# Rescheduling of the attention pipeline (score and ring banks, row-maximum steps, PV lag) and of the rope, router and rank prologue

A Trainium2 kernel in raw Bass, reviewed for correctness before it was run.

## The reference

~~~python
import numpy as np
import jax
import jax.numpy as jnp
def _softmax(x, axis=-1):
    return jax.nn.softmax(x, axis=axis)
def _gelu(x):
    return jax.nn.gelu(x, approximate=True)
def _silu(x):
    return jax.nn.silu(x)
def _sigmoid(x):
    return jax.nn.sigmoid(x)
def _layernorm(x, axis=-1, eps=1e-05):
    m = jnp.mean(x, axis=axis, keepdims=True)
    v = jnp.var(x, axis=axis, keepdims=True)
    return (x - m) / jnp.sqrt(v + eps)
def _scatter_add(tgt, idx, src, axis=0):
    return tgt.at[idx].add(src)
def _segment_sum(src, seg, n):
    return jax.ops.segment_sum(src, seg, n)
kernel_name = 'mk_prb_d1_jaxref_r8_cda484'
def setup_inputs(seed: int=0):
    np.random.seed(seed)
    _w = jnp.asarray
    def _L0_attn_setup():
        import math
        import jax, jax.numpy as jnp
        import numpy as np
        DIM = 128
        N_HEADS = 16
        HEAD_DIM = DIM // N_HEADS
        MAX_SEQ_LEN = 512
        ROPE_BASE = 10000.0
        def _rope_tables(seq_len):
            inv_freq = 1.0 / ROPE_BASE ** (jnp.arange(0, HEAD_DIM, 2, dtype=jnp.float32) / HEAD_DIM)
            t = jnp.arange(seq_len, dtype=jnp.float32)
            freqs = jnp.outer(t, inv_freq)
            return (jnp.cos(freqs), jnp.sin(freqs))
        def _rotate_half(x):
            x1 = x[..., 0::2]
            x2 = x[..., 1::2]
            return jnp.stack([-x2, x1], axis=-1).reshape(x.shape)
        def _apply_rope(xq, xk, cos, sin):
            cos = jnp.repeat(cos, 2, axis=-1)[None, None]
            sin = jnp.repeat(sin, 2, axis=-1)[None, None]
            xq_out = xq * cos + _rotate_half(xq) * sin
            xk_out = xk * cos + _rotate_half(xk) * sin
            return (xq_out, xk_out)
        key = jax.random.key(seed)
        kx, kq, kk, kv, ko = jax.random.split(key, 5)
        B, S = (1, 512)
        x = jax.random.normal(kx, (B, S, DIM), dtype=jnp.float32)
        scale = 0.02
        Wq = jax.random.normal(kq, (DIM, DIM), dtype=jnp.float32) * scale
        Wk = jax.random.normal(kk, (DIM, DIM), dtype=jnp.float32) * scale
        Wv = jax.random.normal(kv, (DIM, DIM), dtype=jnp.float32) * scale
        Wo = jax.random.normal(ko, (DIM, DIM), dtype=jnp.float32) * scale
        return {'x': x, 'Wq': Wq, 'Wk': Wk, 'Wv': Wv, 'Wo': Wo}
    _L0_attn_in = _L0_attn_setup()
    def _L0_ffn_setup():
        import jax, jax.numpy as jnp
        import numpy as np
        B, S, H = (2, 256, 128)
        E, F, K = (64, 64, 8)
        G, TG = (8, 4)
        SCALE = 2.5
        F_SH = 64
        def _gate(x, gate_w, gate_bias):
            scores = jax.nn.sigmoid(x @ gate_w.T)
            sc = scores + gate_bias[None, :]
            T = x.shape[0]
            group_scores = jax.lax.top_k(sc.reshape(T, G, E // G), 2)[0].sum(-1)
            _, gidx = jax.lax.top_k(group_scores, TG)
            gmask = jnp.zeros((T, G), sc.dtype).at[jnp.arange(T)[:, None], gidx].set(1.0)
            smask = jnp.repeat(gmask, E // G, axis=1)
            masked = jnp.where(smask > 0, sc, -jnp.inf)
            _, tidx = jax.lax.top_k(masked, K)
            tw = jnp.take_along_axis(scores, tidx, axis=1)
            tw = tw / (tw.sum(-1, keepdims=True) + 1e-20)
            return (tidx, tw * SCALE)
        key = jax.random.key(seed)
        ks = jax.random.split(key, 9)
        def w(k, shape, fan_in):
            return jax.random.normal(k, shape, jnp.float32) / np.float32(np.sqrt(fan_in))
        return {'hidden_states': jax.random.normal(ks[0], (B, S, H), jnp.float32), 'gate_w': w(ks[1], (E, H), H), 'gate_bias': jax.random.normal(ks[2], (E,), jnp.float32) * 0.01, 'We_gate': w(ks[3], (E, H, F), H), 'We_up': w(ks[4], (E, H, F), H), 'We_down': w(ks[5], (E, F, H), F), 'Ws_gate': w(ks[6], (H, F_SH), H), 'Ws_up': w(ks[7], (H, F_SH), H), 'Ws_down': w(ks[8], (F_SH, H), F_SH)}
    _L0_ffn_in = _L0_ffn_setup()
    _d = {'L0_attn_x': _L0_attn_in['x'], 'L0_attn_Wq': _L0_attn_in['Wq'], 'L0_attn_Wk': _L0_attn_in['Wk'], 'L0_attn_Wv': _L0_attn_in['Wv'], 'L0_attn_Wo': _L0_attn_in['Wo'], 'L0_ffn_gate_w': _L0_ffn_in['gate_w'], 'L0_ffn_gate_bias': _L0_ffn_in['gate_bias'], 'L0_ffn_We_gate': _L0_ffn_in['We_gate'], 'L0_ffn_We_up': _L0_ffn_in['We_up'], 'L0_ffn_We_down': _L0_ffn_in['We_down'], 'L0_ffn_Ws_gate': _L0_ffn_in['Ws_gate'], 'L0_ffn_Ws_up': _L0_ffn_in['Ws_up'], 'L0_ffn_Ws_down': _L0_ffn_in['Ws_down']}
    _x0 = _d['L0_attn_x']
    _d['L0_attn_x'] = jax.random.normal(jax.random.fold_in(jax.random.key(seed), 1), (1, 2048, 128), dtype=_x0.dtype)
    del _x0
    return _d
def reference(L0_attn_x, L0_attn_Wq, L0_attn_Wk, L0_attn_Wv, L0_attn_Wo, L0_ffn_gate_w, L0_ffn_gate_bias, L0_ffn_We_gate, L0_ffn_We_up, L0_ffn_We_down, L0_ffn_Ws_gate, L0_ffn_Ws_up, L0_ffn_Ws_down):
    def _L0_attn_ref(x, Wq, Wk, Wv, Wo):
        import math
        import jax, jax.numpy as jnp
        import numpy as np
        DIM = 128
        N_HEADS = 16
        HEAD_DIM = DIM // N_HEADS
        MAX_SEQ_LEN = 512
        ROPE_BASE = 10000.0
        def _rope_tables(seq_len):
            inv_freq = 1.0 / ROPE_BASE ** (jnp.arange(0, HEAD_DIM, 2, dtype=jnp.float32) / HEAD_DIM)
            t = jnp.arange(seq_len, dtype=jnp.float32)
            freqs = jnp.outer(t, inv_freq)
            return (jnp.cos(freqs), jnp.sin(freqs))
        def _rotate_half(x):
            x1 = x[..., 0::2]
            x2 = x[..., 1::2]
            return jnp.stack([-x2, x1], axis=-1).reshape(x.shape)
        def _apply_rope(xq, xk, cos, sin):
            cos = jnp.repeat(cos, 2, axis=-1)[None, None]
            sin = jnp.repeat(sin, 2, axis=-1)[None, None]
            xq_out = xq * cos + _rotate_half(xq) * sin
            xk_out = xk * cos + _rotate_half(xk) * sin
            return (xq_out, xk_out)
        B, S, _ = x.shape
        q = (x @ Wq.T).reshape(B, S, N_HEADS, HEAD_DIM).transpose(0, 2, 1, 3)
        k = (x @ Wk.T).reshape(B, S, N_HEADS, HEAD_DIM).transpose(0, 2, 1, 3)
        v = (x @ Wv.T).reshape(B, S, N_HEADS, HEAD_DIM).transpose(0, 2, 1, 3)
        cos, sin = _rope_tables(S)
        q, k = _apply_rope(q, k, cos, sin)
        scores = jnp.einsum('bhqd,bhkd->bhqk', q, k) / math.sqrt(HEAD_DIM)
        mask = jnp.triu(jnp.full((S, S), -jnp.inf, dtype=scores.dtype), k=1)
        scores = scores + mask[None, None]
        probs = jax.nn.softmax(scores, axis=-1)
        out = jnp.einsum('bhqk,bhkd->bhqd', probs, v)
        out = out.transpose(0, 2, 1, 3).reshape(B, S, DIM)
        return out @ Wo.T
    def _L0_ffn_ref(hidden_states, gate_w, gate_bias, We_gate, We_up, We_down, Ws_gate, Ws_up, Ws_down):
        import jax, jax.numpy as jnp
        import numpy as np
        B, S, H = (2, 256, 128)
        E, F, K = (64, 64, 8)
        G, TG = (8, 4)
        SCALE = 2.5
        F_SH = 64
        def _gate(x, gate_w, gate_bias):
            scores = jax.nn.sigmoid(x @ gate_w.T)
            sc = scores + gate_bias[None, :]
            T = x.shape[0]
            group_scores = jax.lax.top_k(sc.reshape(T, G, E // G), 2)[0].sum(-1)
            _, gidx = jax.lax.top_k(group_scores, TG)
            gmask = jnp.zeros((T, G), sc.dtype).at[jnp.arange(T)[:, None], gidx].set(1.0)
            smask = jnp.repeat(gmask, E // G, axis=1)
            masked = jnp.where(smask > 0, sc, -jnp.inf)
            _, tidx = jax.lax.top_k(masked, K)
            tw = jnp.take_along_axis(scores, tidx, axis=1)
            tw = tw / (tw.sum(-1, keepdims=True) + 1e-20)
            return (tidx, tw * SCALE)
        b, s, h = hidden_states.shape
        x = hidden_states.reshape(-1, h).astype(jnp.float32)
        tidx, tw = _gate(x, gate_w, gate_bias)
        T = x.shape[0]
        w_dense = jnp.zeros((T, E), tw.dtype).at[jnp.arange(T)[:, None], tidx].add(tw)
        def body(acc, ws):
            wg, wu, wdn, cw = ws
            hmid = jax.nn.silu(x @ wg) * (x @ wu)
            return (acc + cw[:, None] * (hmid @ wdn), None)
        y, _ = jax.lax.scan(body, jnp.zeros_like(x), (We_gate, We_up, We_down, w_dense.T))
        y = y.reshape(b, s, h)
        shared = jax.nn.silu(hidden_states @ Ws_gate) * (hidden_states @ Ws_up) @ Ws_down
        return y + shared
    x = L0_attn_x
    xn = _layernorm(x, axis=-1)
    x = x + _L0_attn_ref(xn, L0_attn_Wq, L0_attn_Wk, L0_attn_Wv, L0_attn_Wo) + _L0_ffn_ref(xn, L0_ffn_gate_w, L0_ffn_gate_bias, L0_ffn_We_gate, L0_ffn_We_up, L0_ffn_We_down, L0_ffn_Ws_gate, L0_ffn_Ws_up, L0_ffn_Ws_down)
    return x
_drawn_inputs = setup_inputs
def setup_inputs(seed=0):
    import zlib
    import numpy as np
    out = dict(_drawn_inputs(seed))
    spreads = {}
    factors = {'L0_attn_Wq': 8.0, 'L0_attn_Wk': 8.0, 'L0_attn_Wv': 8.0, 'L0_attn_Wo': 8.0}
    for name, (base, spread) in spreads.items():
        noise = np.random.default_rng([zlib.crc32(name.encode()), seed]).standard_normal(out[name].shape)
        drawn = base * np.exp(spread * noise) if base else spread * noise
        out[name] = jnp.asarray(drawn.astype(out[name].dtype))
    for name, factor in factors.items():
        out[name] = (out[name] * factor).astype(out[name].dtype)
    return out
~~~

## The kernel before

This version passed the check below.

Parts that the change does not touch are left out, as marked.

~~~python
from contextlib import ExitStack
import numpy as np
import concourse.bass as bass
from concourse import mybir
ALU = mybir.AluOpType
ACT = mybir.ActivationFunctionType
AX = mybir.AxisListType
F32 = mybir.dt.float32
BF16 = mybir.dt.bfloat16
I32 = mybir.dt.int32
P = 128
T = 2048
NT = T // P
H, DH = 16, 8
HG = 4
NG = H // HG
CH = 512
NC = T // CH
E, F, K = 64, 64, 8
G, TG = 8, 4
ROUTE_SCALE = 2.5
EPS = 1e-5
SLOT_TILES = 192
XT_TILES = SLOT_TILES + NT
ZFILLS, EARLY_ZFILLS = 16, 7
WGAP = 4
WLOADS = 8
GATHERS = 6
FB = 4
FSTEPS = XT_TILES // FB
UNROLL = 4
HALF = 64
PRODUCTS = 6
SHIFT_ROW = PRODUCTS * DH
Q_PART = [0, 0, 1, 1, 0, 2]
K_PART = [0, 1, 0, 1, 2, 0]
NEG = -1e30
LOW, MARK = -3e38, 3.3e38
ORDER = [list(range(NC))] * (NG - 1) + [list(range(NC))[::-1]]
CHUNKS = [(g, c) for g in range(NG) for c in ORDER[g]]
SIZE = [HG * HG * (c + 1) for _, c in CHUNKS]
END = [sum(SIZE[:m + 1]) for m in range(len(SIZE))]
UNITS_G = END[NC - 1]
QUADS_G = UNITS_G // HG
TILES = [4 * c + r for c in ORDER[-1] for r in range(4)]
LAG = 2
MARGIN = 10
SUM_FROM, SUM_TO = 6, 290
WEIGH_FROM = 222
PROBS = 16
RING = [4, 5, 7]
SPARE = FB * (UNROLL - 1)
RING = [4, 5, 7]
CONST = ["ident", "rot", "ltri", "mask_q", "mask_k", "tri", "kid"]
CONST_W = [P, P, P, P, P, G * G, 2]
CONST_AT = {n: sum(CONST_W[:i]) for i, n in enumerate(CONST)}
def unit_of(u):
    m = next(m for m in range(len(END)) if u < END[m])
    g, c = CHUNKS[m]
    j, hh = divmod(u - END[m] + SIZE[m], HG)
    return m, g, c, hh, j, max(0, j - 4 * c) * P
def block_of(k):
    m = next(m for m in range(len(END)) if k < END[m])
    g, c = CHUNKS[m]
    r, rest = divmod(k - END[m] + SIZE[m], HG * (c + 1))
    hh, kb = divmod(rest, c + 1)
    return m, g, c, hh, r, kb, (CH if kb < c else P * (r + 1))
def blocks_before(u):
    due = [(END[m] - SIZE[m] - MARGIN, END[m]) for m in range(len(END))]
    best = 0.0
    for ua, ba in due:
        for ub, bb in due:
            if ua <= u <= ub:
                best = max(best, ba if ua == ub else ba + (bb - ba) * (u - ua) / (ub - ua))
    if u >= due[-1][0]:
        best = END[-1]
    return int(best + 0.999)
def plan():
    steps, pending = [], []
    nb, half = 0, UNITS_G * NG // 2
    quads = []
    parts = [(i, j) for i in TILES for j in range(K + 1)]
    def block():
        nonlocal nb
        steps.append(("block", nb))
        nb += 1
        if nb in END:
            steps.append(("max_done", END.index(nb)))
            pending.append([3, ("shift", END.index(nb))])
        tick()
    def tick():
        for p in pending:
            p[0] -= 1
        while pending and pending[0][0] <= 0:
            steps.append(pending.pop(0)[1])
    def quad():
        v = quads.pop(0)
        steps.append(("pv", v))
        if HG * (v + 1) in END:
            m = END.index(HG * (v + 1))
            steps.append(("o_copy", m))
            if m % NC == NC - 1 and m + 1 < len(END):
                steps.append(("values", m // NC + 1))
            pending.append([4, ("norm", m)])
            if m // NC == NG - 1:
                pending.append([8, ("project", m)])
                pending.append([12, ("emit", m)])
    while nb < blocks_before(0):
        block()
    steps.append(("values", 0))
    for u in range(END[-1]):
        if u == half:
            while quads:
                quad()
            while pending:
                tick()
            steps.append(("experts", 0))
        steps.append(("unit", u))
        tick()
        if u < UNITS_G and u % (UNITS_G // NT) == 0:
            steps.append(("match", u // (UNITS_G // NT)))
        if WEIGH_FROM <= u < WEIGH_FROM + 4 * NT and u % 4 == 0:
            steps.append(("weigh", (u - WEIGH_FROM) // 4))
        if (u + 1) % UNITS_G == 0 and u // UNITS_G + 2 < NG:
            steps.append(("load", u // UNITS_G + 2))
        while nb < blocks_before(u + 1):
            block()
        if u % HG == HG - 1:
            quads.append(u // HG)
        if quads and (u - LAG) % HG == HG - 1:
            quad()
        gone = (u - half - SUM_FROM) / (SUM_TO - SUM_FROM)
        while parts and gone * len(TILES) * (K + 1) > len(TILES) * (K + 1) - len(parts):
            steps.append(("combine", parts.pop(0)))
    assert not parts and nb == END[-1]
    while quads:
        quad()
    while pending:
        tick()
    return steps
def wait(eng, semaphore, value):
    if not (isinstance(value, int) and value <= 0):
        eng.wait_ge(semaphore, value)
def build(nc, x, wq, wk, wv, wo, gate_w, gate_bias, we_gate, we_up, we_down, ws_gate, ws_up, ws_down,
# ... lines 145 to 147 left out
    q_rows = nc.dram_tensor("q_rows", (H, HALF, T), BF16, kind="Internal").ap()
    k_rows = nc.dram_tensor("k_rows", (H, HALF, T), BF16, kind="Internal").ap()
    x_slots = nc.dram_tensor("x_slots", ((XT_TILES + SPARE) * P, P), F32, kind="Internal").ap()
    y_slots = nc.dram_tensor("y_slots", ((XT_TILES + SPARE) * P, P), F32, kind="Internal").ap()
    owner_d = nc.dram_tensor("owner_d", (2 * P,), I32, kind="Internal").ap()
    with ExitStack() as ctx:
        def sb(name, shape, dt=F32):
            return ctx.enter_context(nc.sbuf_tensor(name, shape, dt))
        def sem(name):
            return ctx.enter_context(nc.semaphore(name))
        ps = ctx.enter_context(nc.psum_tensor("ps", [P, 8, 512], F32))
        O_BANK = 6
# ... lines 160 to 193 left out
        wraw = arena[:, 3 * T:3 * T + 5 * P]
        wT = arena[:, 3 * T + 5 * P:3 * T + 10 * P + E]
        ring = probs[:, :, :].rearrange("p b n -> p (b n)")
        biased, running, chosen = (ring[:, 1024 * n:1024 * n + 1024] for n in range(3))
        gt, eq = ring[:, 3072:4096], ring[:, 4096:5120]
        bias_b = ring[:, 5632:5696]
        top2, grank, gkeep = (ring[:, 7744 + P * n:7744 + P * n + P] for n in range(3))
        rope_p = [[w_gu[:, 1024 * b + 512 * n:1024 * b + 512 * n + 512] for n in range(2)] for b in range(2)]
        rope_t = [w_gu[:, 2048:2560], w_gu[:, 2560:3072], w_gu[:, 7168:7680], ring[:, 6464:6976]]
        attn_f = attn[:, :, :].rearrange("p i d -> p (i d)")
        part_at = [w_gu[:, 3072:3840], w_gu[:, 3840:4608], ring[:, 5696:6464], ring[:, 6976:7744],
                   attn_f[:, 0:768], attn_f[:, 768:1536]]
        parts = [[a[:, 256 * n:256 * n + 256].bitcast(BF16) for n in range(3)] for a in part_at]
        PARTS = len(parts)
        score = w_gu[:, 4608:5632]
        slot, onehot, kept_score = arena[:, 4096:5120], arena[:, 5120:5632], arena[:, 5760:6784]
        product = [arena[:, a:a + 512].rearrange("p (k e) -> p k e", k=K) for a in (5120, 6784, 7296, 7808)]
        match = [arena[:, 256 * i:256 * i + 256].bitcast(BF16).rearrange("p (k e) -> p k e", k=K) for i in range(NT)]
        level = [ring[:, 3072 + a:3072 + a + n] for a, n in (
            (0, 512), (512, 512), (1024, 256), (1280, 256), (1536, 256), (1792, 256),
            (2048, 128), (2176, 128), (2304, 128), (2432, 128))]
        best = w_gu[:, 0:128].rearrange("p (i k) -> p i k", k=K)
        slot8 = arena[:, 5632:5760].rearrange("p (i k) -> p i k", k=K)
        chosenb = w_gu[:, 256:768].bitcast(BF16)
# ... lines 218 to 260 left out
        STEPS = plan()
# ... lines 262 to 269 left out
        def wait_ring(eng, s):
            for a in range(len(RING)):
                wait(eng, s_free[a], (taken[s] + len(RING) - 1 - a) // len(RING))
        def expert_steps(eng, fstep):
            for first in (0, UNROLL):
# ... lines 275 to 292 left out
        def _(sp):
# ... lines 294 to 320 left out
            for b in range(PARTS):
                sp.wait_ge(s_prt[b], 16 * PRODUCTS * len(range(b, 2 * NC, PARTS)))
            sp.wait_ge(s_qzero, 2)
            def load_group(g):
                for hh in range(HG):
                    r0 = HALF * (hh % 2)
                    for dst, rows, at in ((qs, q_rows, (HG * (g % 2) + hh) * T),
                                          (ks, k_rows, (HG // 2 * (g % 2) + hh // 2) * T)):
                        sp.dma_start(dst[r0:r0 + HALF, at:at + T], rows[HG * g + hh]).then_inc(s_grp[g % 2], 16)
            load_group(0)
            load_group(1)
# ... lines 332 to 369 left out
            def fstep(first, b):
                if at := stage(first, b, 0):
                    off, place = at
                    wait(sp, s_fxt, first + (off - (UNROLL - 1)))
                    sp.dma_start(x_in[place].rearrange("p (r d) -> p r d", r=FB),
                                 x_slots[bass.ds(FB * P * first + FB * P * off, FB * P), :].rearrange(
# ... lines 376 to 380 left out
        def _(pool):
            q3 = qs[:, :].rearrange("p (b m o n) -> p b m o n", b=2, m=HG // 2, o=2)
            for o in range(2):
                r0 = HALF * (1 - o)
                wait(pool, s_qzero, o)
                pool.memset(q3[r0:r0 + HALF, :, :, o, :], 0.0).then_inc(s_qzero, 1)
            pool.wait_ge(s_qzero, 2)
# ... lines 388 to 406 left out
            for n in range(ZFILLS - EARLY_ZFILLS):
                wait(pool, s_zrest[n % 2], 16 * (n // 2))
                zero_slots(pool, EARLY_ZFILLS + n).then_inc(s_zrest[n % 2], 16)
            pool.wait_ge(s_xn, NT)
            pool.wait_ge(s_idx, 1)
            pool.wait_ge(s_zfill, 16 * EARLY_ZFILLS)
            for b in range(2):
                pool.wait_ge(s_zrest[b], 16 * len(range(b, ZFILLS - EARLY_ZFILLS, 2)))
            pool.wait_ge(s_ready, 1)
            pool.wait_ge(s_kept, 1)
            for b in range(PARTS):
                pool.wait_ge(s_prt[b], 16 * PRODUCTS * len(range(b, 2 * NC, PARTS)))
            w_gu3 = w_gu[:, :].rearrange("p (e f) -> p e f", e=E + 1)
            for w_s, at in ((ws_gate, 0), (ws_up, F)):
# ... lines 421 to 428 left out
            for i in range(NT):
                pool.wait_ge(s_match, i + 1)
                wait(pool, s_weigh, i - len(product) + 1)
                nc.gpsimd.tensor_tensor(product[i % len(product)], match[i], kept_score.rearrange(
                    "p (i e) -> p i e", e=E)[:, i:i + 1, :].broadcast_to([P, K, E]), ALU.mult).then_inc(s_prod, 1)
            pool.wait_ge(s_weigh, NT)
            pool.dma_start(w_dn[:, E * P:], ws_down).then_inc(s_wdn[0], 16)
            for n in range(WLOADS):
                e0, e1 = E // WLOADS * n, E // WLOADS * (n + 1)
                wait(pool, s_wdn[n % 2], 16 * (n // 2 + (n % 2 == 0)))
                pool.dma_start(w_dn[:, P * e0:P * e1].rearrange("f (e d) -> f e d", e=e1 - e0),
                               we_down[e0:e1].rearrange("e f d -> f e d")).then_inc(s_wdn[n % 2], 16)
# ... lines 441 to 452 left out
            for a, i in enumerate(TILES):
                wait(pool, s_comb, a - GATHERS + 1)
                for j in range(K):
                    pool.indirect_dma_start(gathered[a % GATHERS][:, j, :], None, y_slots[0:XT_TILES * P, :],
# ... lines 457 to 459 left out
        def _(act):
            act.wait_ge(s_cb, 5)
            act.wait_ge(s_var, 1)
            nc.scalar.activation(std[:, 0, :], mv[:, :, 1], ACT.Sqrt, bias=epsc[:, 0:1]).then_inc(s_std, 1)
            act.wait_ge(s_wt, 1)
            nc.scalar.copy(wT[:, 0:256], ps[:, 0, 0:256]).then_inc(s_wtc, 1)
            act.wait_ge(s_wt, 2)
            nc.scalar.copy(wT[:, 256:512], ps[:, 1, 0:256]).then_inc(s_wtc, 1)
            act.wait_ge(s_wt, 3)
            nc.scalar.copy(wT[:, 512:704], ps[:, 2, 0:192]).then_inc(s_wtc, 1)
            nc.scalar.copy(woT[:, :], ps[:, 2, 256:384]).then_inc(s_wtc, 1)
            for c in range(NC):
                act.wait_ge(s_xt, c + 1)
                nc.scalar.copy(xnT[:, CH * c:CH * c + CH], ps[:, 3 + c, :]).then_inc(s_xtc, 1)
            for b in range(2):
                act.wait_ge(s_lg, b + 1)
                nc.scalar.activation(score[:, 512 * b:512 * b + 512], ps[:, b, :], ACT.Sigmoid).then_inc(s_sig, 1)
            for n in range(2 * NC + 1):
                if n < 2 * NC:
                    act.wait_ge(s_rope, n + 1)
                    if n >= PARTS:
                        act.wait_ge(s_prt[n % PARTS], 16 * PRODUCTS * (n // PARTS))
                    nc.scalar.copy(parts[n % PARTS][0], rope_t[n % 2]).then_inc(s_hi, 1)
                if n >= 1:
                    act.wait_ge(s_r1, n)
                    nc.scalar.copy(parts[(n - 1) % PARTS][1], rope_t[2 + (n - 1) % 2]).then_inc(s_mid, 1)
            for c in range(NC):
                act.wait_ge(s_v, c + 1)
                nc.scalar.copy(v_all[:, 4 * c:4 * c + 4, :].rearrange("p i d -> p (i d)"), ps[:, 7 - c % 2, :]
                               ).then_inc(s_vc, 1)
            act.wait_ge(s_v, NC)
            nc.scalar.copy(kept_score, score).then_inc(s_kept, 1)
            act.wait_ge(s_ready, 1)
            act.wait_ge(s_vset, 2)
            def step(s):
                kind, n = s
                if kind == "unit":
                    w = CH - unit_of(n)[-1]
                    act.wait_ge(s_sc, n + 1)
                    wait(act, s_pv, (n - PROBS) // HG + 1)
                    if n == UNITS_G * NG // 2 + 5120 // CH:
                        for b in range(2):
                            act.wait_ge(s_fout[b], 16 * (FSTEPS // 2))
                    nc.scalar.activation(probs[:, n % PROBS, 0:w], ps[:, n % 4, 0:w], ACT.Exp,
                                         scale=float(DH) ** -0.5).then_inc(s_exp, 1)
                elif kind == "values":
                    wait(act, s_pv, QUADS_G * n)
                    nc.scalar.copy(v_g[:, :, :, 0:DH], v_all[:, :, HG * DH * n:HG * DH * (n + 1)].rearrange(
                        "p i (h d) -> p i h d", h=HG)).then_inc(s_vg, 1)
                elif kind == "o_copy":
                    act.wait_ge(s_pv, END[n] // HG)
                    wait(act, s_ot, n)
                    nc.scalar.copy(o_sb[:, :], ps[:, O_BANK, :]).then_inc(s_ocp, 1)
                elif kind == "project":
                    act.wait_ge(s_at, n % NC + 1)
                    wait(act, s_pr, n % NC)
                    bank = ring_place(s)[0]
                    nc.scalar.copy(a_T, ps[:, bank, :]).then_inc(ring_sem(bank), 1)
                elif kind == "experts":
                    experts()
            def experts():
                def fstep(first, b):
                    if at := stage(first, b, 0):
                        off, place = at
                        act.wait_ge(s_fxt, first + (off + 1))
                        wait(act, s_fgu, first + (off - 1))
                        nc.scalar.copy(x_T[place % 2], ps[:, place % 2, :]).then_inc(s_fxc, 1)
                    if at := stage(first, b, 1):
                        off, place = at
                        act.wait_ge(s_fgu, first + (off + 1))
                        wait(act, s_fh, first + (off - 1))
                        gate = ps[:, 2 + place % 2, :].rearrange("p (r f) -> p r f", r=FB)[:, :, 0:F]
                        nc.scalar.activation(gated[place % 2].rearrange("p (r f) -> p r f", r=FB), gate, ACT.Silu
                                             ).then_inc(s_fe, 1)
                    if at := stage(first, b, 2):
                        off, place = at
                        act.wait_ge(s_fht, first + (off + 1))
                        wait(act, s_fy, first + (off - 1))
                        for o in range(2):
                            nc.scalar.copy(h_T[place % 2][:, 2 * P * o:2 * P * o + 2 * P],
                                           ps[F * o:F * o + F, 4 + place % 2, 0:2 * P]).then_inc(s_fhc, 1)
                expert_steps(act, fstep)
            for s in STEPS:
                step(s)
        @block.vector
        def _(dve):
            chain = [0]
            summed = [0]
            def link(ins, later=False):
                chain[0] = chain[0] + 1
                ins.then_inc(s_dv, 1)
                if not later:
                    dve.wait_ge(s_dv, chain[0])
            V = nc.vector
            V.memset(zrow[:, :], 0.0).then_inc(s_zset, 1)
            V.memset(onesb[:, :], 1.0).then_inc(s_zset, 1)
            V.memset(epsc[:, :], EPS).then_inc(s_cb, 1)
            V.memset(owner[:, :], E * P).then_inc(s_cb, 1)
# ... lines 558 to 569 left out
            V.tensor_copy(ltrib[:, :], c_("ltri")).then_inc(s_cb, 1)
            V.memset(nmb[:, :, :], 0.0).then_inc(s_cb, 1)
            dve.wait_ge(s_std, 1)
            link(V.reciprocal(std[:, 1, :], std[:, 0, :]))
            for i in range(NT):
                V.tensor_scalar(xn[:, i, :], acc[:, i, :], mv[:, i, 0:1], std[:, 1, i:i + 1],
                                ALU.subtract, ALU.mult).then_inc(s_xn, 1)
            dve.wait_ge(s_cs, 32)
            for n in range(2 * NC):
                c, b = n % NC, 2 + 2 * (n % 2)
                t0, t1 = rope_p[n % 2]
                dve.wait_ge(s_rp, n + 1)
                wait(dve, s_rope, n - 1)
                V.tensor_tensor(t0, ps[:, b, :], cos_s[:, CH * c:CH * c + CH], ALU.mult)
                link(V.tensor_tensor(t1, ps[:, b + 1, :], sin_s[:, CH * c:CH * c + CH], ALU.mult))
# ... lines 585 to 588 left out
            def ie(a, n=E):
                return a.rearrange("p (i e) -> p i e", e=n)
            dve.wait_ge(s_sig, 2)
            dve.wait_ge(s_bias, 16)
            link(V.tensor_tensor(ie(biased), ie(score), bias_b.rearrange("p (a e) -> p a e", a=1)
# ... lines 594 to 624 left out
            link(V.tensor_tensor(ie(running, 8), ie(running, 8), low8, ALU.add))
            for i in range(NT):
                last = V.max(best[:, i, :], ie(running)[:, i, :])
            link(last)
            for i in range(NT):
                last = V.match_replace(ie(chosen)[:, i, :], best[:, i, :], ie(running)[:, i, :], MARK)
            link(last)
            link(V.tensor_scalar(chosen, chosen, 3.2e38, None, ALU.is_ge))
            V.tensor_copy(chosenb, chosen).then_inc(s_chosen, 1)
            dve.wait_ge(s_rank, 3)
            link(V.tensor_scalar(ntile_i, ps[:, 7, 0:E], float(P - 1), None, ALU.add))
            link(V.tensor_scalar(ntile_i, ntile_i, 7, None, ALU.logical_shift_right))
            link(V.tensor_copy(ntile, ntile_i))
            link(V.tensor_tensor_scan(tend, ones64[:, :], ntile, 0.0, ALU.mult, ALU.add))
            link(V.tensor_tensor(tbase, tend, ntile, ALU.subtract))
            link(V.tensor_scalar(tbase, tbase, float(P), 1.0, ALU.mult, ALU.add))
            base16 = tbase.rearrange("p (a e) -> p a e", a=1).broadcast_to([P, NT // 2, E])
            for b in range(2):
                last = V.tensor_tensor(ie(slot)[:, 8 * b:8 * b + 8, :], ps[:, b, :].rearrange("p (i e) -> p i e", e=E),
                                       base16, ALU.add)
            link(last)
            link(V.tensor_tensor(slot, slot, chosen, ALU.mult))
            for i in range(NT):
                last = V.max(slot8[:, i, :], ie(slot)[:, i, :])
            link(last)
            V.tensor_scalar(idx[:, :, :], slot8, -1.0, None, ALU.add).then_inc(s_idx, 1)
            for col in range(2):
                V.tensor_scalar(onehot[:, E * col:E * col + E], tend, c_("kid")[:, col:col + 1], None, ALU.is_le)
# ... lines 653 to 658 left out
            def step(s):
                kind, n = s
                if kind == "block":
                    m, _, _, hh, r, kb, w = block_of(n)
                    dve.wait_ge(s_m, n + 1)
                    bank = ring_place(s)[0]
                    V.tensor_reduce(mp[:, m % 2, HG * r + hh, kb:kb + 1], ps[:, bank, 0:w], AX.X, ALU.max
                                    ).then_inc(ring_sem(bank), 1)
                elif kind == "max_done":
                    c = CHUNKS[n][1]
                    wait_ring(dve, s)
                    link(V.tensor_reduce(nm[:, :], mp[:, n % 2, :, 0:c + 1], AX.X, ALU.max, negate=True))
                    wait(dve, s_nmt, n)
                    link(V.tensor_copy(nmb[:, :, 0], nm[:, :]))
                    link(V.tensor_tensor(nmr[:, 0, :], nm[:, :], nmb[:, :, 0], ALU.subtract))
                    link(V.tensor_copy(nmb[:, :, 1], nmr[:, 0, :]))
                    V.tensor_tensor(nmb[:, :, 2], nmr[:, 0, :], nmb[:, :, 1], ALU.subtract).then_inc(s_nmb, 1)
                elif kind == "match":
                    V.tensor_tensor(match[n], ie(slot)[:, n:n + 1, :].broadcast_to([P, K, E]),
                                    slot8[:, n, :].rearrange("p (k a) -> p k a", a=1).broadcast_to([P, K, E]),
                                    ALU.is_equal).then_inc(s_match, 1)
                elif kind == "weigh":
                    dve.wait_ge(s_prod, n + 1)
                    V.tensor_reduce(pos_w[:, n, :], product[n % len(product)], AX.X, ALU.add).then_inc(s_weigh, 1)
                elif kind == "shift":
                    dve.wait_ge(s_nmt, n + 1)
                    wait(dve, s_shr[n % 2], 64 * (n // 2))
                    bank = ring_place(s)[0]
                    V.tensor_copy(shiftT[:, n % 2, :], ps[0:3 * HG, bank, 0:CH // 2].bitcast(BF16)
# ... lines 688 to 699 left out
                elif kind == "combine":
# ... lines 701 to 705 left out
                    else:
                        if j == 1:
                            dve.wait_ge(s_gat[a % GATHERS], 16 * K * (a // GATHERS + 1))
                        dve.wait_ge(s_dv, summed[0])
                        ins = V.scalar_tensor_tensor(acc[:, i, :], gathered[a % GATHERS][:, j - 1, :],
                                                     pos_w[:, i, j - 1:j], acc[:, i, :], ALU.mult, ALU.add)
                        if j < K:
                            link(ins, later=True)
                        else:
                            ins.then_inc(s_comb, 1)
                    summed[0] = chain[0]
                elif kind == "emit":
                    c = CHUNKS[n][1]
                    dve.wait_ge(s_pr, n % NC + 1)
                    dve.wait_ge(s_comb, 4 * (n % NC + 1))
                    wait(dve, s_out, 16 * (n % NC))
                    bank = ring_place(s)[0]
                    V.tensor_tensor(o_out, ps[:, bank, :], acc[:, 4 * c:4 * c + 4, :].rearrange(
# ... lines 724 to 733 left out
            def experts():
                def fstep(first, b):
                    if at := stage(first, b, 1):
                        off, place = at
                        dve.wait_ge(s_fe, first + (off + 1))
                        wait(dve, s_fht, first + (off - 1))
                        up = ps[:, 2 + place % 2, :].rearrange("p (r f) -> p r f", r=FB)[:, :, F:2 * F]
                        V.tensor_tensor(h_sb[place % 2].rearrange("p (r f) -> p r f", r=FB), up,
                                        gated[place % 2].rearrange("p (r f) -> p r f", r=FB), ALU.mult
                                        ).then_inc(s_fh, 1)
                    if at := stage(first, b, 3):
                        off, place = at
                        dve.wait_ge(s_fy, first + (off + 1))
                        wait(dve, s_fout[place % 2], 8 * first + 16 * (off // 2))
                        V.tensor_copy(y_sb[place % 2], ps[:, 6 + place % 2, :]).then_inc(s_fyc, 1)
                expert_steps(dve, fstep)
# ... lines 750 to 752 left out
        def _(pe):
# ... lines 754 to 757 left out
            for n in range(2):
                pe.matmul(ps[:, n, 0:2 * P], wraw[:, n * P:n * P + P], turned, start=True, stop=True).then_inc(s_wt, 1)
            pe.transpose(ps[:, 2, 0:P], wraw[:, 2 * P:3 * P], ident)
            pe.transpose(ps[:, 2, P:P + E], wraw[0:E, 4 * P:5 * P], ident[0:E, 0:E])
            pe.transpose(ps[:, 2, 2 * P:3 * P], wraw[:, 3 * P:4 * P], ident).then_inc(s_wt, 1)
            for i in range(NT):
                pe.wait_ge(s_xn, i + 1)
                last = pe.transpose(ps[:, 3 + i // 4, P * (i % 4):P * (i % 4) + P], xn[:, i, :], ident)
                if i % 4 == 3:
                    last.then_inc(s_xt, 1)
            pe.wait_ge(s_wtc, 4)
            for i in range(NT):
                pe.wait_ge(s_xtc, i // 4 + 1)
                last = pe.matmul(ps[:, i // 8, E * (i % 8):E * (i % 8) + E], xnT[:, P * i:P * i + P],
                                 wT[:, 5 * P:5 * P + E], start=True, stop=True)
                if i % 8 == 7:
                    last.then_inc(s_lg, 1)
            def rope(n):
                z, c = 2 * P * (1 - n // NC), n % NC
                if n >= 2:
                    pe.wait_ge(s_rope, n - 1)
                b = 2 + 2 * (n % 2)
                pe.matmul(ps[:, b, :], wT[:, z:z + P], xnT[:, CH * c:CH * c + CH], start=True, stop=True)
                pe.matmul(ps[:, b + 1, :], wT[:, z + P:z + 2 * P], xnT[:, CH * c:CH * c + CH], start=True, stop=True
                          ).then_inc(s_rp, 1)
            for n in range(2 * NC):
                rope(n)
            for c in range(NC):
                if c >= 2:
                    pe.wait_ge(s_vc, c - 1)
                for r in range(4):
                    i = 4 * c + r
                    last = pe.matmul(ps[:, 7 - c % 2, P * r:P * r + P], xnT[:, P * i:P * i + P],
                                     wT[:, 4 * P:5 * P], start=True, stop=True)
                last.then_inc(s_v, 1)
            pe.wait_ge(s_chosen, 1)
            pe.wait_ge(s_cb, 5)
            pe.wait_ge(s_zset, 2)
            pe.wait_ge(s_sig, 2)
            pe.wait_ge(s_vc, NC)
            ch3 = chosenb.rearrange("p (i e) -> p i e", e=E)
            for b in range(2):
                i0, i1 = 8 * b, 8 * b + 8
                pe.matmul(ps[:, b, :], ltrib[:, :], chosenb[:, 512 * b:512 * b + 512], start=True, stop=False)
                for j in range(i1 - 1):
                    a = max(i0, j + 1)
                    last = pe.matmul(ps[:, b, E * (a - i0):512].rearrange("p (i e) -> p i e", e=E), onesb[:, :],
                                     ch3[:, j:j + 1, :].broadcast_to([P, i1 - a, E]), start=False, stop=j == i1 - 2)
                last.then_inc(s_rank, 1)
            for i in range(NT):
                last = pe.matmul(ps[:, 7, 0:E], onesb[:, :], ch3[:, i, :], start=i == 0, stop=i == NT - 1)
            last.then_inc(s_rank, 1)
            pe.wait_ge(s_ready, 1)
            def step(s):
                kind, n = s
                if kind == "block":
                    m, g, c, hh, r, kb, w = block_of(n)
                    if n % UNITS_G == 0:
                        pe.wait_ge(s_grp[g % 2], 16 * 2 * HG * (g // 2 + 1))
                    at, used = ring_place(s)
                    wait(pe, ring_sem(at), used)
                    bank = ps[:, at, :]
                    diag = kb == c
                    q0, k0 = (HG * (g % 2) + hh) * T + CH * c + P * r, (HG // 2 * (g % 2) + hh // 2) * T + CH * kb
                    last = pe.matmul(bank[:, 0:w], qs[:, q0:q0 + P], ks[:, k0:k0 + w], start=True, stop=not diag)
                    if diag:
                        last = pe.matmul(bank[:, w - P:w], identb[:, :], maskqb[:, :], start=False, stop=True)
                    last.then_inc(s_m, 1)
                elif kind == "unit":
                    m, g, c, hh, j, skip = unit_of(n)
                    if n == END[m] - SIZE[m]:
                        pe.wait_ge(s_shr[m % 2], 64 * (m // 2 + 1))
                    wait(pe, s_exp, n - 3)
                    dst = ps[:, n % 4, 0:CH - skip]
                    diag = j >= 4 * c
                    q0, k0 = (HG * (g % 2) + hh) * T + CH * c, (HG // 2 * (g % 2) + hh // 2) * T + P * j
                    last = pe.matmul(dst, ks[:, k0:k0 + P], qs[:, q0 + skip:q0 + CH], start=True, stop=not diag)
                    if diag:
                        last = pe.matmul(dst[:, 0:P], identb[:, :], maskkb[:, :], start=False, stop=True)
                    last.then_inc(s_sc, 1)
                elif kind == "pv":
                    pe.wait_ge(s_exp, HG * n + HG)
                    m, g, c, _, j, skip = unit_of(HG * n)
                    if HG * n == END[m] - SIZE[m]:
                        wait(pe, s_ocp, m)
                    if n % QUADS_G == 0:
                        pe.wait_ge(s_vg, g + 1)
# ... lines 845 to 848 left out
                elif kind == "shift":
                    pe.wait_ge(s_nmb, n + 1)
                    bank, used = ring_place(s)
                    wait(pe, ring_sem(bank), used)
                    xb = ps[0:3 * HG, bank, 0:CH // 2].bitcast(BF16)
                    for r in range(4):
                        last = pe.transpose(xb[:, P * r:P * r + P], nmb[:, HG * r:HG * r + HG, :].rearrange(
                            "p h t -> p (h t)"), identb[:, :])
                    last.then_inc(s_nmt, 1)
                elif kind == "norm":
                    pe.wait_ge(s_ocp, n + 1)
                    bank, used = ring_place(s)
                    wait(pe, ring_sem(bank), used)
                    for r in range(4):
                        last = pe.transpose(ps[:, bank, P * r:P * r + P], o_sb[:, P * r:P * r + P], ident)
# ... lines 864 to 883 left out
            def experts(s):
                pe.wait_ge(s_exp, UNITS_G * NG // 2)
                wait_ring(pe, s)
                pe.wait_ge(s_ocp, NC * NG // 2)
# ... lines 888 to 895 left out
                def fstep(first, b):
                    if at := stage(first, b, 0):
                        off, place = at
                        pe.wait_ge(s_fin[place], 16 // UNROLL * first + 16 * (off // UNROLL + 1))
                        wait(pe, s_fxc, first + (off - 1))
                        for r in range(FB):
                            last = pe.transpose(ps[:, place % 2, P * r:P * r + P], x_in[place][:, P * r:P * r + P],
                                                ident)
                        last.then_inc(s_fxt, 1)
                    if at := stage(first, b, 1):
                        off, place = at
                        experts_of = owners(first, off)
                        pe.wait_ge(s_fxc, first + (off + 1))
                        wait(pe, s_fh, first + (off - 1))
                        for r, e in enumerate(experts_of):
                            last = pe.matmul(ps[:, 2 + place % 2, P * r:P * r + P], x_T[place % 2][:, P * r:P * r + P],
                                             w_gu[:, bass.ds(e, 2 * F)], start=True, stop=True)
                        last.then_inc(s_fgu, 1)
                    if at := stage(first, b, 2):
                        off, place = at
                        pe.wait_ge(s_fh, first + (off + 1))
                        wait(pe, s_fhc, 2 * first + 2 * (off - 1))
                        for r in range(FB // 2):
                            last = pe.transpose(ps[:, 4 + place % 2, P * r:P * r + P],
                                                h_sb[place % 2][:, P * r:P * r + P], ident)
                        last.then_inc(s_fht, 1)
                    if at := stage(first, b, 3):
                        off, place = at
                        experts_of = owners(first, off)
                        pe.wait_ge(s_fhc, 2 * first + 2 * (off + 1))
                        wait(pe, s_fyc, first + (off - 1))
                        for r, e in enumerate(experts_of):
                            at_r = 2 * (r % 2) + r // 2
# ... lines 929 to 935 left out
def tables():
# ... lines 937 to 953 left out
    rows = np.tile(np.repeat(angle.T, 2, axis=0), (H, 1))
    return consts, np.ascontiguousarray(np.cos(rows)), np.ascontiguousarray(np.sin(rows))
_INS = ['L0_attn_x', 'L0_attn_Wq', 'L0_attn_Wk', 'L0_attn_Wv', 'L0_attn_Wo', 'L0_ffn_gate_w', 'L0_ffn_gate_bias',
        'L0_ffn_We_gate', 'L0_ffn_We_up', 'L0_ffn_We_down', 'L0_ffn_Ws_gate', 'L0_ffn_Ws_up', 'L0_ffn_Ws_down']
_OUTS = [((1, T, P), 'float32')]
def kernel(**inputs):
# ... lines 960 to 966 left out
    for name, a in given:
        arrays[f"in_{name}_dram"] = a
        args.append(nc.dram_tensor(f"in_{name}_dram", a.shape, _mybir.dt.from_np(a.dtype), kind="ExternalInput").ap())
    for i, (shape, dtype) in enumerate(_OUTS):
        dt = _mybir.dt.from_np(_np.dtype(dtype))
        args.append(nc.dram_tensor(f"out_{i}_dram", shape, dt, kind="ExternalOutput").ap())
# ... lines 973 to 976 left out
~~~

## The change

The change shortens stalls between the engines. Scores rotate through three PSUM banks so that the max, shift, norm and projection ring gets a fourth. The five dependent row-maximum operations are spread over successive blocks instead of running as one stalled chain on the vector engine. In the prologue, rope starts as soon as the first transposed chunks arrive, with router logits and sigmoid behind it. All eight rope split buffers exist at once, and tile counts are produced before ranks so that the slot arithmetic can start early.

~~~diff
--- before.py
+++ after.py
@@ -42,16 +42,16 @@
 END = [sum(SIZE[:m + 1]) for m in range(len(SIZE))]
 UNITS_G = END[NC - 1]
 QUADS_G = UNITS_G // HG
 TILES = [4 * c + r for c in ORDER[-1] for r in range(4)]
-LAG = 2
-MARGIN = 10
-SUM_FROM, SUM_TO = 6, 290
+MARGIN = 16
+SUM_FROM, SUM_TO = 50, 305
 WEIGH_FROM = 222
+SPLITS, SHIFT_AFTER = 5, 4
 PROBS = 16
-RING = [4, 5, 7]
+SCORES = 3
+RING = [3, 4, 5, 7]
 SPARE = FB * (UNROLL - 1)
-RING = [4, 5, 7]
 CONST = ["ident", "rot", "ltri", "mask_q", "mask_k", "tri", "kid"]
 CONST_W = [P, P, P, P, P, G * G, 2]
 CONST_AT = {n: sum(CONST_W[:i]) for i, n in enumerate(CONST)}
 def unit_of(u):
@@ -77,18 +77,27 @@
     return int(best + 0.999)
 def plan():
     steps, pending = [], []
     nb, half = 0, UNITS_G * NG // 2
-    quads = []
+    quads, splits = [], []
     parts = [(i, j) for i in TILES for j in range(K + 1)]
     def block():
         nonlocal nb
         steps.append(("block", nb))
         nb += 1
+        if splits:
+            split()
         if nb in END:
-            steps.append(("max_done", END.index(nb)))
-            pending.append([3, ("shift", END.index(nb))])
+            splits.extend((END.index(nb), k) for k in range(SPLITS))
+            split()
+            while splits and nb == END[-1]:
+                split()
         tick()
+    def split():
+        m, k = splits.pop(0)
+        steps.append(("max_done", (m, k)))
+        if k == SPLITS - 1:
+            pending.append([SHIFT_AFTER, ("shift", m)])
     def tick():
         for p in pending:
             p[0] -= 1
         while pending and pending[0][0] <= 0:
@@ -100,12 +109,12 @@
             m = END.index(HG * (v + 1))
             steps.append(("o_copy", m))
             if m % NC == NC - 1 and m + 1 < len(END):
                 steps.append(("values", m // NC + 1))
-            pending.append([4, ("norm", m)])
+            pending.append([8, ("norm", m)])
             if m // NC == NG - 1:
-                pending.append([8, ("project", m)])
-                pending.append([12, ("emit", m)])
+                pending.append([12, ("project", m)])
+                pending.append([16, ("emit", m)])
     while nb < blocks_before(0):
         block()
     steps.append(("values", 0))
     for u in range(END[-1]):
@@ -113,8 +122,9 @@
             while quads:
                 quad()
             while pending:
                 tick()
+            assert not splits
             steps.append(("experts", 0))
         steps.append(("unit", u))
         tick()
         if u < UNITS_G and u % (UNITS_G // NT) == 0:
@@ -126,9 +136,9 @@
         while nb < blocks_before(u + 1):
             block()
         if u % HG == HG - 1:
             quads.append(u // HG)
-        if quads and (u - LAG) % HG == HG - 1:
+        if len(quads) > 1 and u % HG == 1:
             quad()
         gone = (u - half - SUM_FROM) / (SUM_TO - SUM_FROM)
         while parts and gone * len(TILES) * (K + 1) > len(TILES) * (K + 1) - len(parts):
             steps.append(("combine", parts.pop(0)))
@@ -201,9 +211,9 @@
         rope_p = [[w_gu[:, 1024 * b + 512 * n:1024 * b + 512 * n + 512] for n in range(2)] for b in range(2)]
         rope_t = [w_gu[:, 2048:2560], w_gu[:, 2560:3072], w_gu[:, 7168:7680], ring[:, 6464:6976]]
         attn_f = attn[:, :, :].rearrange("p i d -> p (i d)")
         part_at = [w_gu[:, 3072:3840], w_gu[:, 3840:4608], ring[:, 5696:6464], ring[:, 6976:7744],
-                   attn_f[:, 0:768], attn_f[:, 768:1536]]
+                   attn_f[:, 0:768], attn_f[:, 768:1536], w_gu[:, 5632:6400], w_gu[:, 6400:7168]]
         parts = [[a[:, 256 * n:256 * n + 256].bitcast(BF16) for n in range(3)] for a in part_at]
         PARTS = len(parts)
         score = w_gu[:, 4608:5632]
         slot, onehot, kept_score = arena[:, 4096:5120], arena[:, 5120:5632], arena[:, 5760:6784]
@@ -470,12 +480,14 @@
             nc.scalar.copy(woT[:, :], ps[:, 2, 256:384]).then_inc(s_wtc, 1)
             for c in range(NC):
                 act.wait_ge(s_xt, c + 1)
                 nc.scalar.copy(xnT[:, CH * c:CH * c + CH], ps[:, 3 + c, :]).then_inc(s_xtc, 1)
-            for b in range(2):
-                act.wait_ge(s_lg, b + 1)
-                nc.scalar.activation(score[:, 512 * b:512 * b + 512], ps[:, b, :], ACT.Sigmoid).then_inc(s_sig, 1)
             for n in range(2 * NC + 1):
+                if n == 2 * NC - 2:
+                    for b in range(2):
+                        act.wait_ge(s_lg, b + 1)
+                        nc.scalar.activation(score[:, 512 * b:512 * b + 512], ps[:, b, :], ACT.Sigmoid
+                                             ).then_inc(s_sig, 1)
                 if n < 2 * NC:
                     act.wait_ge(s_rope, n + 1)
                     if n >= PARTS:
                         act.wait_ge(s_prt[n % PARTS], 16 * PRODUCTS * (n // PARTS))
@@ -499,9 +511,9 @@
                     wait(act, s_pv, (n - PROBS) // HG + 1)
                     if n == UNITS_G * NG // 2 + 5120 // CH:
                         for b in range(2):
                             act.wait_ge(s_fout[b], 16 * (FSTEPS // 2))
-                    nc.scalar.activation(probs[:, n % PROBS, 0:w], ps[:, n % 4, 0:w], ACT.Exp,
+                    nc.scalar.activation(probs[:, n % PROBS, 0:w], ps[:, n % SCORES, 0:w], ACT.Exp,
                                          scale=float(DH) ** -0.5).then_inc(s_exp, 1)
                 elif kind == "values":
                     wait(act, s_pv, QUADS_G * n)
                     nc.scalar.copy(v_g[:, :, :, 0:DH], v_all[:, :, HG * DH * n:HG * DH * (n + 1)].rearrange(
@@ -543,9 +555,9 @@
                 step(s)
         @block.vector
         def _(dve):
             chain = [0]
-            summed = [0]
+            summed, split_at = [0], [0]
             def link(ins, later=False):
                 chain[0] = chain[0] + 1
                 ins.then_inc(s_dv, 1)
                 if not later:
@@ -630,17 +642,18 @@
                 last = V.match_replace(ie(chosen)[:, i, :], best[:, i, :], ie(running)[:, i, :], MARK)
             link(last)
             link(V.tensor_scalar(chosen, chosen, 3.2e38, None, ALU.is_ge))
             V.tensor_copy(chosenb, chosen).then_inc(s_chosen, 1)
-            dve.wait_ge(s_rank, 3)
+            dve.wait_ge(s_rank, 1)
             link(V.tensor_scalar(ntile_i, ps[:, 7, 0:E], float(P - 1), None, ALU.add))
             link(V.tensor_scalar(ntile_i, ntile_i, 7, None, ALU.logical_shift_right))
             link(V.tensor_copy(ntile, ntile_i))
             link(V.tensor_tensor_scan(tend, ones64[:, :], ntile, 0.0, ALU.mult, ALU.add))
             link(V.tensor_tensor(tbase, tend, ntile, ALU.subtract))
             link(V.tensor_scalar(tbase, tbase, float(P), 1.0, ALU.mult, ALU.add))
             base16 = tbase.rearrange("p (a e) -> p a e", a=1).broadcast_to([P, NT // 2, E])
             for b in range(2):
+                dve.wait_ge(s_rank, b + 2)
                 last = V.tensor_tensor(ie(slot)[:, 8 * b:8 * b + 8, :], ps[:, b, :].rearrange("p (i e) -> p i e", e=E),
                                        base16, ALU.add)
             link(last)
             link(V.tensor_tensor(slot, slot, chosen, ALU.mult))
@@ -664,16 +677,26 @@
                     bank = ring_place(s)[0]
                     V.tensor_reduce(mp[:, m % 2, HG * r + hh, kb:kb + 1], ps[:, bank, 0:w], AX.X, ALU.max
                                     ).then_inc(ring_sem(bank), 1)
                 elif kind == "max_done":
-                    c = CHUNKS[n][1]
-                    wait_ring(dve, s)
-                    link(V.tensor_reduce(nm[:, :], mp[:, n % 2, :, 0:c + 1], AX.X, ALU.max, negate=True))
-                    wait(dve, s_nmt, n)
-                    link(V.tensor_copy(nmb[:, :, 0], nm[:, :]))
-                    link(V.tensor_tensor(nmr[:, 0, :], nm[:, :], nmb[:, :, 0], ALU.subtract))
-                    link(V.tensor_copy(nmb[:, :, 1], nmr[:, 0, :]))
-                    V.tensor_tensor(nmb[:, :, 2], nmr[:, 0, :], nmb[:, :, 1], ALU.subtract).then_inc(s_nmb, 1)
+                    m, k = n
+                    if k == 0:
+                        wait_ring(dve, s)
+                        ins = V.tensor_reduce(nm[:, :], mp[:, m % 2, :, 0:CHUNKS[m][1] + 1], AX.X, ALU.max, negate=True)
+                    else:
+                        dve.wait_ge(s_dv, split_at[0])
+                    if k == 1:
+                        wait(dve, s_nmt, m)
+                        ins = V.tensor_copy(nmb[:, :, 0], nm[:, :])
+                    elif k == 2:
+                        ins = V.tensor_tensor(nmr[:, 0, :], nm[:, :], nmb[:, :, 0], ALU.subtract)
+                    elif k == 3:
+                        ins = V.tensor_copy(nmb[:, :, 1], nmr[:, 0, :])
+                    elif k == 4:
+                        V.tensor_tensor(nmb[:, :, 2], nmr[:, 0, :], nmb[:, :, 1], ALU.subtract).then_inc(s_nmb, 1)
+                    if k < SPLITS - 1:
+                        link(ins, later=True)
+                        split_at[0] = chain[0]
                 elif kind == "match":
                     V.tensor_tensor(match[n], ie(slot)[:, n:n + 1, :].broadcast_to([P, K, E]),
                                     slot8[:, n, :].rearrange("p (k a) -> p k a", a=1).broadcast_to([P, K, E]),
                                     ALU.is_equal).then_inc(s_match, 1)
@@ -765,24 +788,25 @@
                 last = pe.transpose(ps[:, 3 + i // 4, P * (i % 4):P * (i % 4) + P], xn[:, i, :], ident)
                 if i % 4 == 3:
                     last.then_inc(s_xt, 1)
             pe.wait_ge(s_wtc, 4)
-            for i in range(NT):
-                pe.wait_ge(s_xtc, i // 4 + 1)
-                last = pe.matmul(ps[:, i // 8, E * (i % 8):E * (i % 8) + E], xnT[:, P * i:P * i + P],
-                                 wT[:, 5 * P:5 * P + E], start=True, stop=True)
-                if i % 8 == 7:
-                    last.then_inc(s_lg, 1)
             def rope(n):
                 z, c = 2 * P * (1 - n // NC), n % NC
+                pe.wait_ge(s_xtc, 1 if n == 0 else 3 if n < 3 else NC)
                 if n >= 2:
                     pe.wait_ge(s_rope, n - 1)
                 b = 2 + 2 * (n % 2)
                 pe.matmul(ps[:, b, :], wT[:, z:z + P], xnT[:, CH * c:CH * c + CH], start=True, stop=True)
                 pe.matmul(ps[:, b + 1, :], wT[:, z + P:z + 2 * P], xnT[:, CH * c:CH * c + CH], start=True, stop=True
                           ).then_inc(s_rp, 1)
             for n in range(2 * NC):
                 rope(n)
+            for i in range(NT):
+                pe.wait_ge(s_xtc, i // 4 + 1)
+                last = pe.matmul(ps[:, i // 8, E * (i % 8):E * (i % 8) + E], xnT[:, P * i:P * i + P],
+                                 wT[:, 5 * P:5 * P + E], start=True, stop=True)
+                if i % 8 == 7:
+                    last.then_inc(s_lg, 1)
             for c in range(NC):
                 if c >= 2:
                     pe.wait_ge(s_vc, c - 1)
                 for r in range(4):
@@ -795,19 +819,19 @@
             pe.wait_ge(s_zset, 2)
             pe.wait_ge(s_sig, 2)
             pe.wait_ge(s_vc, NC)
             ch3 = chosenb.rearrange("p (i e) -> p i e", e=E)
+            for i in range(NT):
+                last = pe.matmul(ps[:, 7, 0:E], onesb[:, :], ch3[:, i, :], start=i == 0, stop=i == NT - 1)
+            last.then_inc(s_rank, 1)
             for b in range(2):
                 i0, i1 = 8 * b, 8 * b + 8
                 pe.matmul(ps[:, b, :], ltrib[:, :], chosenb[:, 512 * b:512 * b + 512], start=True, stop=False)
                 for j in range(i1 - 1):
                     a = max(i0, j + 1)
                     last = pe.matmul(ps[:, b, E * (a - i0):512].rearrange("p (i e) -> p i e", e=E), onesb[:, :],
                                      ch3[:, j:j + 1, :].broadcast_to([P, i1 - a, E]), start=False, stop=j == i1 - 2)
                 last.then_inc(s_rank, 1)
-            for i in range(NT):
-                last = pe.matmul(ps[:, 7, 0:E], onesb[:, :], ch3[:, i, :], start=i == 0, stop=i == NT - 1)
-            last.then_inc(s_rank, 1)
             pe.wait_ge(s_ready, 1)
             def step(s):
                 kind, n = s
                 if kind == "block":
@@ -826,10 +850,10 @@
                 elif kind == "unit":
                     m, g, c, hh, j, skip = unit_of(n)
                     if n == END[m] - SIZE[m]:
                         pe.wait_ge(s_shr[m % 2], 64 * (m // 2 + 1))
-                    wait(pe, s_exp, n - 3)
-                    dst = ps[:, n % 4, 0:CH - skip]
+                    wait(pe, s_exp, n - SCORES + 1)
+                    dst = ps[:, n % SCORES, 0:CH - skip]
                     diag = j >= 4 * c
                     q0, k0 = (HG * (g % 2) + hh) * T + CH * c, (HG // 2 * (g % 2) + hh // 2) * T + P * j
                     last = pe.matmul(dst, ks[:, k0:k0 + P], qs[:, q0 + skip:q0 + CH], start=True, stop=not diag)
                     if diag:
~~~

## The check

The check is the build for the chip, then a run in the instruction-level simulator with its race detector on. The run must end, and the outputs must be finite and agree with the reference within bounds. The ways it can end:

A. it passes
B. a data race: two accesses to the same memory (SBUF, PSUM or DRAM) that nothing orders, a PSUM bank conflict among them
C. a semaphore race: a wait that different increments can meet, or an increment or clear that is not ordered with a wait and can change what the wait sees
D. deadlock or hang: instructions wait on each other for ever, whether the build finds the cycle, the simulator stops, or the run times out
E. NaN or inf turns up in an output or on the way
F. wrong values: finite, but they differ from the reference by more than the check allows
G. a read of memory that was never written or still holds another tile's data, or an access out of bounds
H. the build refuses the kernel: no space, an operand or instruction that the hardware rules do not allow, or a check of the builder such as low-precision accumulation
I. the chip stops the program with an error

## The review, before the run

**Score banks.** Units write `ps[:, n % SCORES]`, banks 0–2. Unit n reuses the bank of n-3, which is free at `s_exp` ≥ n-2, and the code waits `n - SCORES + 1`. ACT uses the same modulus. The ring is now 3, 4, 5, 7 and O_BANK is 6, so the sets are disjoint. `wait_ring` is written in `len(RING)`.

**Experts.** They use all eight banks. Entry waits for `s_exp`, the whole ring and `s_ocp`. The exit guard is not shown, but the old version already needed it for bank 3, then a score bank.

**Block plan.** With MARGIN 16, each due point lies SIZE + 16 blocks ahead of its unit. The envelope is u + 80 for u in 80..464, and 48 blocks come before unit 0. At u = 320, nb is 400. The last END crossed is 368, at u = 288, and its splits end at block 372. So `assert not splits` holds.

**Shift deadlines.** The slow tail is the risk.
- m=12: block 544 at u=464, last split near 470, first unit 480.
- m=13: 528, near 534, first unit 544.
- m=14: 576, near 584, first unit 592.
- m=15: flushed at 608, shift near 612, first unit 624.

Norm, project and emit entries ahead in `pending` delay a shift by at most 16 ticks and do not fall in those windows.

**Split maximum.** k=0 keeps `wait_ring`, which orders the `mp` reads. Each k ≥ 1 waits `s_dv` ≥ `split_at[0]`, so the nm, nmb and nmr reads are ordered. Other links in between only raise `chain`, and DVE completes in order. k=4 has no `s_dv` increment, but k=1 of the next chunk waits `s_nmt` ≥ m, which follows PE's wait on `s_nmb`. Shift m-1 precedes split (m,1) even where only 16 blocks separate them. `mp` alternates, and its old reader was already waited for.

**PV lag.** Quad v is issued after unit 4v+9. The exp of unit 4v+16 waits for that PV, so 16 probability slots suffice. At the end, PV 155 is at u=629, norm 14 at u=637, and PVs 158 and 159 and o_copy 15 follow. So `s_ot` ≥ 15 can be met.

**Combines.** 144 parts run from u = 370 to about 625. Emit 12 is near u=558 and needs 36 parts, done near 434. The others have slack too, and `assert not parts` holds.

**Prologue.** Rope 0 writes banks 2 and 3, covered by `s_wtc` 4 and `s_xtc` 1. Rope 1 writes 4 and 5, covered by `s_xtc` 3. Rope 2 needs chunk 2, also 3. From rope 3 on the wait is 4. Each wait covers the bank and the operand.

ACT takes the sigmoid at n=6, waiting for logits behind rope 7. Rope 7 needs `s_rope` ≥ 6, which ACT already saw in its n=5 trip, so there is no cycle. The later `kept_score` read of `score` is ordered: V chunk 3 waits `s_vc` 2, increments that follow the sigmoids in ACT's queue.

**Rank.** Counts go to bank 7 and raise `s_rank` to 1; the two rank banks raise it to 2 and 3. DVE waits 1, then `b + 2`. `pe.wait_ge(s_vc, NC)` and `s_sig` 2 free banks 7, 0 and 1.

**Least trusted place.** The new split buffers are `w_gu[:, 5632:6400]` and `w_gu[:, 6400:7168]`. Visible neighbours are `score`, ending at 5632, and `rope_t` at 7168, so they fit exactly. Pool waits for every `s_prt[b]` before loading weights. An alias in the omitted lines, or a scratch in `ntile`/`tbase` overlapping `chosenb` now that DVE starts before the rank matmuls finish, would be a race. Semaphore lists must also be sized by PARTS and RING. Nothing shown suggests otherwise.

Numerics are unchanged: same operations, different order of issue.

Chances: A 86%, B 5%, C 1%, D 3%, E 1%, F 2%, G 1%, H 1%, I 0%.

Forecast: A

## The result

The version passed the check.

## Which parts matter

Each of these was run through the same check:

- the change without its part at lines 205 to 503 (from `attn_f[:, 0:768], attn_f[:, 768:1536]]`) of the kernel before: deadlocked ("DeadlockException: Deadlock detected! / simulate(): machine quiescent with 26 timeline(s) still parked — deadlock: /   core 0 I-1367: parked on SemWait { wait: SyncWait { sync_type: semaphore, id: 120, ant_name: Some("s_lg"), wait_mode: sem_ge_imm, wait_value: Some(1), wait_reg: None }, receive_overhead_ns: 8 }")
- the change without its part at lines 799 to 831 (from `for b in range(2):`) of the kernel before: failed with a data race ("PsumBankConflict: PSUM bank conflict (core 0): DVE READ(ps) and the earlier PE WRITE(ps) both use PSUM bank 7, partitions 0-31, and nothing orders them: the earlier instruction is PE instruction #96 and engine DVE is only synchronized with PE instructions through #77. Two engines may not access one 2048-byte PSUM bank within the same 32-partition quadrant at the same time, reads included and whether or not their bytes overlap (here partitions 0-127 on PE and 0-127 on DVE): the bank is one single-ported RAM per partition and the hardware does not arbitrat")

## Why

**Logits behind rope.** On PE the logits now stand after all eight `rope(n)`. On ACT the sigmoids stand inside the rope loop, under `if n == 2 * NC - 2:`, that is, before trip 6.

PE's last rope waits `s_rope` ≥ 6. ACT itself waits for that value in trip 5, before it can stop at `s_lg`. So PE passes rope 7, issues the logits, and both sigmoid waits are met.

The first left-out run decides this. With ACT's block back in front of the loop, ACT stops at `s_lg` ≥ 1 before its first rope copy, while the logits lie behind ropes that wait on `s_rope`. The increments of `s_rope` are in lines left out; the deadlock implies that they depend on ACT's rope copies. It deadlocked on exactly that wait. That run also reverted the new split buffers and the Exp bank, so it says nothing about those two.

**Waits that the logits loop used to supply.** Before, that loop waited `s_xtc` up to 4 ahead of any rope. The moved code replaces this with `pe.wait_ge(s_xtc, 1 if n == 0 else 3 if n < 3 else NC)`.
- Rope 0 writes banks 2 and 3, freed by `s_wtc` 4 and `s_xtc` 1.
- Rope 1 writes banks 4 and 5, freed at `s_xtc` 3.
- Rope 2 reads chunk 2, also covered by 3.
- From rope 3 on the wait is 4.

A constant 1 would leave rope 1 writing bank 4 with nothing ordering it after ACT's copy. Not run.

**Rank.** DVE now waits `s_rank` 1 and reads bank 7, so the count matmuls must be the first group. They are, and the two slot adds wait `b + 2`.

The second left-out run put the old PE order back and failed on bank 7. DVE was synchronized only through PE instruction #77. Counting the printed matmuls and transposes from 1 (5, 16, 16, 16, 16, then 8 for the first rank bank) also gives 77. The first increment then meant "bank 0 ranks done", while #96 falls among the 16 counts at 94 to 109. That numbering fits the message, but it assumes nothing else is counted. The value 1 was still met; only its meaning had moved.

**Score banks.** PE and ACT both use `n % SCORES`, PE waits `n - SCORES + 1`, and `RING` took bank 3. Changing only one side would mix a ring bank with a score bank. Both left-out runs reverted one side of this, but each stopped in the prologue first, so that failure is not run.

**Split maximum.** For k ≥ 1, `dve.wait_ge(s_dv, split_at[0])` orders the nm, nmb and nmr chain across the steps in between. The last piece raises `s_nmb`, not `s_dv`. The next chunk's k=1 waits `s_nmt`, which PE raises only after its `s_nmb` wait. Without the `split_at` wait the chain would read results not yet ordered. Not run.

**PV lag.** PV v follows unit 4v+9, or comes sooner for the two quads flushed before the experts and the two at the end, and the exp of unit 4v+16 is the first to need it, so `PROBS = 16` is enough. At the tail, PV 155 follows unit 629 and norm 14 comes at unit 637, ahead of the last `o_copy`.

**Split buffers.** With eight entries, `PARTS` equals `2 * NC`, so no rope trip reuses one. The ranges 5632–6400 and 6400–7168 sit between `score` and `rope_t[2]`. Pool waits for every `s_prt[b]` before it loads `w_gu`.

**Not settled.** The left-out runs speak only to the sigmoid position and the count order. MARGIN, SHIFT_AFTER and the combine window are supported by the pass and by counting alone. How close they are to failing is unknown.

## On a chip

The pass does not show that the new schedule is any faster on a chip; no timing was shown. For the bank hand-overs, the Trainium skill's PSUM page says the hardware does not arbitrate when two engines use one bank and quadrant at once, so a chip run rests on the same semaphores that the race detector accepted.

## The review in hindsight

The forecast was right. Two steps carried most of it, and each left-out run failed where one of them was undone. One is "Rope 7 needs `s_rope` ≥ 6, which ACT already saw in its n=5 trip, so there is no cycle". The other is the tally of `s_rank`: counts raise it to 1, the rank banks to 2 and 3.

Two statements about the tail were looser than the code. The review puts the flush of m=15 at 608 and its shift near 612; counting gives 606 and 609. It also says that norm, project and emit entries "do not fall in those windows". By count, PV 147 at unit 597 queues emit 13 for 16 ticks. The 640th block comes in the trip of unit 606, so shift 15 is queued behind that emit. The emit leaves at unit 608 and the shift at 609, well before unit 624, so the conclusion stands.

The place named as least trusted, chiefly the new split buffers, gave no trouble in the pass, and neither left-out run tested it. Both left-out failures came from the engine order of the prologue.

## What to carry to other kernels

When work moves on one engine, find every other engine that waits for it and check whether its wait must move as well: the logits moved on PE, and leaving ACT's sigmoid wait in front of its rope copies deadlocked. When the order of groups that share one counting semaphore changes, re-derive what each value means at every wait; `s_rank` ≥ 1 was still met with the old order but did not cover bank 7. Also look for waits that the moved code supplied to what used to follow it, as the `s_xtc` waits did here.
